# A change to a kernel

A Trainium2 kernel in Tile. Each change is traced through the code before it is run; then its result is given, and at the end why.

## The inputs

The reference program's inputs, by name, type and shape:

~~~text
x: float32 [8, 2048, 64]
adj: float32 [2048, 2048]
L0_gnn_H: float32 [2048, 64]
L0_gnn_W: float32 [64, 64]
L0_gnn_W_ind: float32 [64, 64]
L0_gnn_a_node: float32 [64]
L0_gnn_a_gn: float32 [64]
L0_gnn_a_ge: float32 [64]
L0_gnn_fcW: float32 [64, 128]
L0_gnn_fcb: float32 [128]
L0_gnn_av: float32 [128]
L1_gnn_W: float32 [64, 64]
L1_gnn_a: float32 [128, 1]
L2_gnn_intervention_value: float32 [1, 64]
L2_gnn_W1: float32 [64, 128]
L2_gnn_b1: float32 [64]
L2_gnn_W2: float32 [64, 64]
L2_gnn_b2: float32 [64]
L3_gnn_embedding: float32 [2048, 16]
L3_gnn_weight: float32 [16, 3, 64, 64]
L3_gnn_bias: float32 [16, 64]
~~~

## The kernel

This version passes the check below. Parts that the changes do not touch are left out, as marked.

~~~python
from contextlib import ExitStack
import concourse.bass as bass
import concourse.tile as tile
from concourse import mybir
from concourse._compat import with_exitstack
from concourse.masks import make_identity
FP = mybir.dt.float32
FR = mybir.dt.float32r
AF = mybir.ActivationFunctionType
OP = mybir.AluOpType
AX = mybir.AxisListType
PSUM = bass.MemoryType.PSUM
DRAM = bass.MemoryType.DRAM
P = 128
B, N, F = 8, 2048, 64
E = 64
NP = B // 2
NT = N // P
CW = 512
NCW = N // CW
# ... lines 21 to 24 left out
def cols(c, w=CW):
    return slice(c * w, (c + 1) * w)
# ... lines 27 to 32 left out
):
    nc = tc.nc
    mm = nc.tensor.matmul
    keep = ctx.enter_context(tc.tile_pool(name="keep", bufs=1))
    dram = ctx.enter_context(tc.tile_pool(name="dram", bufs=1, space=DRAM))
    x2_dram = dram.tile([NP, P, N], FP, name="x2_dram")
    ident = keep.tile([P, P], FP, name="ident")
    make_identity(nc, ident)
    ones = keep.tile([P, P], FP, name="ones")
# ... lines 42 to 44 left out
    avg = keep.tile([P, P], FP, name="avg")
# ... lines 46 to 49 left out
    eps = keep.tile([P, 1], FP, name="eps")
# ... lines 51 to 70 left out
    def layer_norm_relu(dst, src, ps, sb, c, tags=("lnc", "lnq")):
        s = cols(c)
        mean = ps.tile([P, CW], FP, tag="ln", name="mean")
        mm(mean, avg, src[:, s], start=True, stop=True)
        xc = sb.tile([P, CW], FP, tag=tags[0], name="xc")
# ... lines 76 to 78 left out
        var = ps.tile([P, CW], FP, tag="ln", name="var")
        mm(var, avg, q, start=True, stop=True)
        nc.scalar.activation(q, var, AF.Sqrt, bias=eps)
        nc.vector.reciprocal(q, q)
        nc.vector.scalar_tensor_tensor(dst[:, s], xc, 0.0, q, op0=OP.max, op1=OP.mult)
    def transpose_tiles(ps, tag, src, dst, g, copy):
        tp = ps.tile([P, 4, P], FP, tag=tag, name="tp")
# ... lines 86 to 90 left out
    xpool = xs.enter_context(tc.tile_pool(name="x", bufs=1))
    x = []
    for p in range(NP):
        xp = xpool.tile([P, N], FP, name=f"x{p}")
# ... lines 95 to 97 left out
    with ExitStack() as l0:
# ... lines 99 to 114 left out
        nc.vector.tensor_scalar(Av, ones, av, None, op0=OP.mult)
# ... lines 116 to 139 left out
        with ExitStack() as s0:
            ypool = s0.enter_context(tc.tile_pool(name="y", bufs=1))
            Y = ypool.tile([P, NT, NP, P], FP, name="Y")
            with ExitStack() as s1:
# ... lines 144 to 146 left out
                for p in range(NP):
                    hn = hp.tile([P, N], FP, tag="hn", name="hn")
                    for c in range(NCW):
# ... lines 150 to 153 left out
                        py = ps.tile([P, 4, P], FP, tag="yy", name="py", bufs=2)
# ... lines 155 to 158 left out
            sp = s0.enter_context(tc.tile_pool(name="stream", bufs=3))
            sb = s0.enter_context(tc.tile_pool(name="ind_sb", bufs=2))
            ps = s0.enter_context(tc.tile_pool(name="ind_ps", bufs=1, space=PSUM))
            for c in range(NCW):
                acc = [ps.tile([P, CW], FP, tag=f"acc{p}", name=f"acc{p}") for p in range(NP)]
                deg = ps.tile([P, CW], FP, tag="deg", name="deg", bufs=2)
                for g in range(4):
                    at = sp.tile([P, 4, CW], FP, tag="at", name="at")
# ... lines 167 to 187 left out
        with ExitStack() as s0:
# ... lines 189 to 201 left out
                    pa = ps.tile([P, CW], FP, tag="ps", name="pa")
# ... lines 203 to 217 left out
                    transpose_tiles(ps, "ps", hT[p], hN, g, nc.scalar.copy)
                    transpose_tiles(ps, "ps", al, alT, g, nc.vector.tensor_copy)
# ... lines 220 to 228 left out
            pe = ps.tile([P, 256], FP, tag="ps", name="pe")
# ... lines 230 to 235 left out
            pf = ps.tile([P, 2, 256], FP, tag="ps", name="pf")
# ... lines 237 to 240 left out
            pse = ps.tile([P, 2, B, 32], FP, tag="ps", name="pse")
# ... lines 242 to 245 left out
            for i in range(NT):
# ... lines 247 to 256 left out
                tp = ps.tile([P, NP, P], FP, tag="pc", name="tpc")
# ... lines 258 to 262 left out
        with ExitStack() as s0:
            HW = N // 2
# ... lines 265 to 281 left out
            def add(p, c0, acc, b, ep, pick, th, hd):
# ... lines 283 to 301 left out
            for p in range(NP):
                for hf in range(2):
                    c0 = hf * HW
                    acc = ps.tile([P, HW], FP, tag="acc", name="acc")
                    pend = None
                    for b2 in range(2):
# ... lines 308 to 315 left out
                        for ep in range(32):
                            if ep % 4 == 0:
                                pick = picks(b2, ep)
                            now = mix(b, ep, pick[:, ep % 4, :], h2, hg)
# ... lines 320 to 341 left out
    with ExitStack() as l1:
# ... lines 343 to 365 left out
                    transpose_tiles(ps, "tp", hT[p], hN[:, :, p, :], c, nc.vector.tensor_copy)
# ... lines 367 to 369 left out
        with ExitStack() as s0:
# ... lines 371 to 388 left out
            def attend(i0, b, zs):
# ... lines 390 to 392 left out
                for g in range(NT // 2):
                    tp = ps.tile([P, 2, 2, P], FP, tag="tp", name="tp")
# ... lines 395 to 407 left out
                nc.vector.scalar_tensor_tensor(eh, eh, -1.0, oh, op0=OP.add, op1=OP.max)
                nc.vector.tensor_add(xh, xh, eh)
                if b2:
                    nc.sync.dma_start(out=x2_dram[p, :, s], in_=x[p][:, s])
            pend = None
            for ig in range(NCW):
                negs = []
                for k in range(4):
                    i = 4 * ig + k
                    neg = npool.tile([P, N], FP, tag="neg", name="neg")
                    nc.sync.dma_start(out=neg, in_=t["adj"][i * P : (i + 1) * P, :])
                    nc.vector.tensor_scalar(neg, neg, 0.5, NEG, op0=OP.is_le, op1=OP.mult)
                    negs.append(neg)
                for b in range(B):
                    p, b2 = b // 2, b % 2
                    sd = ps.tile([P, N], FP, tag="sd", name="sd", bufs=1)
                    for c in range(NCW):
                        mm(sd[:, cols(c)], A_dst[b2], hT[p][:, cols(c)], start=True, stop=True)
                    for w in range(2):
                        i0 = 4 * ig + 2 * w
                        now = [logits(b, i0 + k, sd, negs[2 * w + k]) for k in range(2)]
                        if pend is not None:
                            attend(*pend)
                        for z, mx in now:
                            softmax(z, mx)
                        pend = (i0, b, [z for z, _ in now])
            attend(*pend)
    xs.close()
    w2 = ctx.enter_context(tc.tile_pool(name="w2", bufs=1))
    aT = []
    for m in range(NT):
        a = w2.tile([P, N], FP, name=f"aT{m}")
        (nc.sync if m % 2 else nc.scalar).dma_start(out=a, in_=t["adjT"][m * P : (m + 1) * P, :])
        aT.append(a)
    W1v = block_diag(w2, t["L2_gnn_W1T"][0:F, :], "W1v")
    W1e = block_diag(w2, t["L2_gnn_W1T"][F : 2 * F, :], "W1e")
    W2 = block_diag(w2, t["L2_gnn_W2T"], "W2")
    b1 = column(w2, t["L2_gnn_b1"], "b1")
    b2c = column(w2, t["L2_gnn_b2"], "b2c")
# ... lines 447 to 454 left out
    with ExitStack() as s0:
        sb = s0.enter_context(tc.tile_pool(name="b3_sb", bufs=1))
        ps = s0.enter_context(tc.tile_pool(name="b3_ps", bufs=2, space=PSUM))
        embT = sb.tile([D3, N], FP, name="embT")
# ... lines 459 to 467 left out
    sb = ctx.enter_context(tc.tile_pool(name="p_sb", bufs=2))
    ps = ctx.enter_context(tc.tile_pool(name="p_ps", bufs=2, space=PSUM))
    def spread(vN, c):
        pe = ps.tile([P, CW], FP, tag="ln", name="pe")
        for m in range(NT):
            mm(pe, vN[:, m, :], aT[m][:, cols(c)], start=m == 0, stop=m == NT - 1)
        return pe
    for p in range(NP):
        xp = sb.tile([P, N], FP, tag="xp", name="xp", bufs=1)
        nc.sync.dma_start(out=xp, in_=x2_dram[p])
        v = sb.tile([P, N], FP, tag="v", name="v", bufs=1)
        vN = sb.tile([P, NT, P], FP, tag="vN", name="vN")
        for c in range(NCW):
            layer_norm_relu(v, xp, ps, sb, c, ("ca", "cb"))
            if c == 0:
                nc.vector.tensor_copy(v[:, 0:1], ivc)
            transpose_tiles(ps, "tp", v, vN, c, nc.scalar.copy)
        for step in range(3):
            last = step == 2
            if not last:
                vN2 = sb.tile([P, NT, P], FP, tag="vN", name="vN")
            for c in range(NCW):
                pe = spread(vN, c)
                ef = sb.tile([P, CW], FP, tag="ca", name="ef")
                nc.vector.tensor_copy(ef, pe)
                ph = ps.tile([P, CW], FP, tag="tp", name="ph")
                mm(ph, W1v, v[:, cols(c)], start=True, stop=False)
                mm(ph, W1e, ef, start=False, stop=True)
                hh = sb.tile([P, CW], FP, tag="cb", name="hh")
                nc.scalar.activation(hh, ph, AF.Relu, bias=b1)
                pv = ps.tile([P, CW], FP, tag="tp", name="pv")
                mm(pv, W2, hh, start=True, stop=True)
                if last:
                    nc.vector.scalar_tensor_tensor(
                        xp[:, cols(c)], pv, b2c, xp[:, cols(c)], op0=OP.add, op1=OP.add
                    )
                else:
                    nc.scalar.activation(v[:, cols(c)], pv, AF.Identity, bias=b2c)
                    transpose_tiles(ps, "tp", v, vN2, c, nc.vector.tensor_copy)
            if not last:
                vN = vN2
        z = sb.tile([P, N], FP, tag="v", name="z", bufs=1)
        zN = sb.tile([P, NT, P], FP, tag="vN", name="zN")
        for c in range(NCW):
            layer_norm_relu(z, xp, ps, sb, c, ("ca", "cb"))
            transpose_tiles(ps, "tp", z, zN, c, nc.scalar.copy)
        y1 = sb.tile([P, N], FP, tag="y1", name="y1", bufs=1)
        yN = sb.tile([P, NT, P], FP, tag="vN", name="yN")
        for c in range(NCW):
            nc.vector.tensor_copy(y1[:, cols(c)], spread(zN, c))
            transpose_tiles(ps, "tp", y1, yN, c, nc.scalar.copy)
        for c in range(NCW):
            pe = spread(yN, c)
            y2 = sb.tile([P, CW], FP, tag="ca", name="y2")
            nc.vector.scalar_tensor_tensor(y2, pe, 2.0, z[:, cols(c)], op0=OP.mult, op1=OP.subtract)
            ot = sb.tile([P, 2, 4, F], FP, tag="cb", name="ot")
            for k in range(4):
                i = 4 * c + k
                ns = slice(i * P, (i + 1) * P)
                px = ps.tile([P, P], FP, tag="tp", name="px")
                nc.tensor.transpose(px, xp[:, ns], ident)
                for h in range(2):
                    u = ps.tile([P, D3, F], FP, tag="u", name="u")
                    uf = u.rearrange("p d o -> p (d o)")
                    for kk, src in enumerate((z[:, ns], y1[:, ns], y2[:, k * P : (k + 1) * P])):
                        for w in range(2):
                            mm(
                                uf[:, cols(w)], src[half(h), :], W3[half(h), kk, cols(w)],
                                start=kk == 0, stop=kk == 2,
                            )
                    pr = sb.tile([P, D3, F], FP, tag="pr", name="pr")
                    nc.vector.tensor_tensor(pr, u, emb[:, i, :, None].to_broadcast([P, D3, F]), op=OP.mult)
                    oo = ot[:, h, k, :]
                    nc.vector.tensor_reduce(oo, pr.rearrange("p d o -> p o d"), AX.X, OP.add)
                    nc.vector.tensor_add(oo, oo, bias3[:, i, :])
                    nc.vector.tensor_add(oo, oo, px[:, half(h)])
            for h in range(2):
                nc.sync.dma_start(
                    out=out[2 * p + h, cols(c), :].rearrange("(k p) f -> p k f", p=P), in_=ot[:, h]
                )
SLOTS, NB = 512, 4
HN = N // 2
LN_EXP = "natural_log_exp_and_others"
# ... lines 551 to 557 stand in the diff
        nc.vector.memset(self.ones, 1.0)
        self.avg = pool.tile([P, P], FP, name="avg_f")
        nc.vector.memset(self.avg, 0.0)
        for b2 in range(2):
            nc.vector.memset(self.avg[half(b2), half(b2)], 1.0 / F)
        self.eps = pool.tile([P, 1], FP, name="eps_f")
        nc.vector.memset(self.eps, EPS)
        self.wide = pool.tile([P, P], FP, name="wide")
        nc.vector.memset(self.wide, 0.0)
        for q in range(4):
            nc.vector.memset(self.wide[32 * q : 32 * q + 32, half(q % 2)], 1.0 / 32)
        self.W1x = pool.tile([P, P + 4], FP, name="W1x")
        for k in ("W1v", "W1e", "W2", "Wvc", "Wec", "cb"):
            setattr(self, k, pool.tile([P, P], FP, name=f"{k}_f"))
        for k in ("b1", "b2c", "ivc", "b1c"):
            setattr(self, k, pool.tile([P, 1], FP, name=f"{k}_f"))
        self.bad = pool.tile([P, 7 + NT * NCW], FP, name="bad")
        nc.vector.memset(self.bad, 0.0)
    def adj_rows(self, m, s):
        return self.t["adjT"][m * P : (m + 1) * P, s].bitcast(FR)
    def column(self, pool, src, name):
        c = pool.tile([P, 1], FP, name=name)
        for b2 in range(2):
            self.nc.sync.dma_start(out=c[half(b2), :], in_=src)
        return c
    def block_diag(self, pool, src, name):
        return self.block_diag_in(pool.tile([P, P], FP, name=name), src)
    def block_diag_in(self, w, src):
        self.nc.vector.memset(w, 0.0)
        for b2 in range(2):
            self.nc.sync.dma_start(out=w[half(b2), half(b2)], in_=src)
# ... lines 589 to 602 left out
    def layer2_weights(self, pool, ps):
        nc, t, mm = self.nc, self.t, self.nc.tensor.matmul
        self.block_diag_in(self.W1v, t["L2_gnn_W1T"][0:F, :])
        self.block_diag_in(self.W1e, t["L2_gnn_W1T"][F : 2 * F, :])
        self.block_diag_in(self.W2, t["L2_gnn_W2T"])
        W2n = self.block_diag(pool, t["L2_gnn_W2"], "W2n")
        for dst, src in ((self.b1, "b1"), (self.b2c, "b2"), (self.ivc, "intervention_value")):
            for b2 in range(2):
                nc.sync.dma_start(out=dst[half(b2), :], in_=t[f"L2_gnn_{src}"])
        for dst, w in ((self.Wvc, self.W1v), (self.Wec, self.W1e)):
            pw = ps.tile([P, P], FP, tag="yy", name="pw2")
            mm(pw, W2n, w, start=True, stop=True)
            nc.vector.tensor_copy(dst, pw)
        pw = ps.tile([P, 1], FP, tag="yy", name="pwc")
        mm(pw, self.W1v, self.b2c, start=True, stop=True)
        nc.vector.tensor_add(self.b1c, pw, self.b1)
        r = pool.tile([P, P], FP, name="b2r")
        for h in range(2):
            nc.vector.tensor_scalar(r[:, half(h)], self.ones, self.b2c, None, op0=OP.mult)
# ... lines 622 to 631 stand in the diff
        nc.vector.tensor_sub(xc, src, mean)
        nc.scalar.activation(q, xc, AF.Square)
        yield
        for c in range(n):
            mm(var[:, cols(c)], self.avg, q[:, cols(c)], start=True, stop=True)
        nc.scalar.activation(q, var, AF.Ln, bias=self.eps)
        nc.scalar.activation(q, q, AF.Exp, scale=-0.5)
        nc.vector.scalar_tensor_tensor(dst, xc, 0.0, q, op0=OP.max, op1=OP.mult)
        yield
    def norm(self, *tiles):
        for _ in self.norm_steps(*tiles):
            pass
def layer0(kit, hn, x1_dram, open_early, late_tile, between):
    tc, nc, t = kit.tc, kit.nc, kit.t
    mm = nc.tensor.matmul
    ident, ones, bad = kit.ident, kit.ones, kit.bad
    ctx = ExitStack()
    w0 = ctx.enter_context(tc.tile_pool(name="v0", bufs=1, reuse_waits="tile"))
    dram = ctx.enter_context(tc.tile_pool(name="h_dram", bufs=1, space=DRAM))
    hi_dram = dram.tile([NT, P, B * F + 2 * B], FP, name="hi_dram")
    lo_dram = dram.tile([NT, P, B * F + 2 * B], FP, name="lo_dram")
    ind_dram = dram.tile([NP, P, N], FP, name="ind_dram")
# ... lines 654 to 660 left out
    lst = sP.enter_context(tc.tile_pool(name="list", bufs=1, reuse_waits="tile"))
    Q = lst.tile([P, NT, 2, E], FR, name="Q")
    slot = lst.tile([P, SLOTS], FP, name="slot")
    mid = lst.tile([P, NT], FP, name="mid")
    width = lst.tile([P, NT], FP, name="width")
    tab = lst.tile([P, B, F], FR, name="tab")
    ntab = lst.tile([P, B, F], FR, name="ntab")
    etab = lst.tile([P, 2 * B], FR, name="etab")
    rden = lst.tile([P, NT, B], FP, name="rden")
    def features(i):
        hi = lst.tile([P, B * F + 2 * B], FR, tag="hhi", name="hhi", bufs=3)
        lo = lst.tile([P, B * F + 2 * B], FR, tag="hlo", name="hlo", bufs=3)
        nc.gpsimd.dma_start(out=hi, in_=hi_dram[i].bitcast(FR))
        nc.gpsimd.dma_start(out=lo, in_=lo_dram[i].bitcast(FR))
        return hi, lo
    with ExitStack() as sA:
        ypool = sA.enter_context(tc.tile_pool(name="yf", bufs=1, reuse_waits="tile"))
        M = ypool.tile([P, NT, 2, E], FP, name="M")
        MT = ypool.tile([E, N], FP, name="MT")
# ... lines 680 to 683 left out
        Y = [ypool.tile([P, NT, NP, P], FR, name=f"Y{k}") for k in range(2)]
        def weights(pool, ps):
# ... lines 686 to 697 left out
            nc.vector.tensor_scalar(Av, ones, av, None, op0=OP.mult)
# ... lines 699 to 702 left out
        def pairs(pool, ps):
# ... lines 704 to 720 left out
            for g in range(2):
                pr = ps.tile([P, 8, E], FP, tag="yy", name="pr")
                for k in range(8):
                    i = 8 * g + k
                    mm(pr[:, k, :], MT[:, i * P : (i + 1) * P], tri[0:E, 0:E], start=True, stop=True)
                nc.vector.tensor_copy(rank[:, 8 * g : 8 * g + 8, :], pr)
# ... lines 727 to 731 left out
            nc.vector.tensor_tensor(rank, rank, first[:, :, None].to_broadcast([P, NT, E]), op=OP.add)
            nc.vector.tensor_tensor(rank, rank, M[:, :, 0, :], op=OP.mult)
            for h in range(2):
                nc.vector.tensor_scalar(Q[:, :, h, :], rank, -1.0, None, op0=OP.add)
            nc.vector.tensor_tensor(mid, first, past, op=OP.add)
            nc.vector.tensor_scalar(mid, mid, -0.5, 0.5, op0=OP.mult, op1=OP.add)
            nc.vector.tensor_scalar(width, deg, 0.5, None, op0=OP.mult)
            lo = pool.tile([P, NT], FP, name="bad_t")
            nc.vector.tensor_reduce(bad[:, 0:1], deg, AX.X, OP.min)
            nc.vector.tensor_scalar(bad[:, 0:1], bad[:, 0:1], 0.5, None, op0=OP.is_lt)
            nc.vector.tensor_scalar(lo, past, SLOTS + 0.5, None, op0=OP.is_gt)
            nc.vector.tensor_reduce(bad[:, 1:2], lo, AX.X, OP.max)
            nc.vector.tensor_reduce(bad[0:E, 2:3], MT, AX.X, OP.max)
            nc.vector.tensor_scalar(bad[0:E, 2:3], bad[0:E, 2:3], 0.5, None, op0=OP.is_lt)
        with ExitStack() as s1:
# ... lines 747 to 750 left out
            for p in range(NP):
                for hf in range(2):
# ... lines 753 to 756 left out
                    mean = ps.tile([P, HN], FP, tag="mean", name="mean", bufs=1)
                    var = ps.tile([P, HN], FP, tag="var", name="var")
                    xc = sb.tile([P, HN], FP, tag="xc", name="xc")
                    q = sb.tile([P, HN], FP, tag="q", name="q")
                    kit.norm(hn[p][:, s], x, mean, var, xc, q)
                    for c in (2 * hf, 2 * hf + 1):
                        py = ps.tile([P, 4, P], FP, tag="yy", name="py")
                        for k in range(4):
                            m = 4 * c + k
                            mm(py[:, k, :], hn[p][:, m * P : (m + 1) * P], W_ind, start=True, stop=True)
                        yh = Y[0][:, 4 * c : 4 * c + 4, p, :]
                        nc.scalar.copy(yh, py)
                        nc.vector.tensor_tensor(Y[1][:, 4 * c : 4 * c + 4, p, :], py, yh.bitcast(FP), op=OP.subtract)
# ... lines 770 to 776 left out
        with ExitStack() as s1:
            sp = s1.enter_context(tc.tile_pool(name="streamf", bufs=6, reuse_waits="tile"))
# ... lines 779 to 783 left out
            BF_ = B * F
# ... lines 785 to 787 left out
            def industry(c):
                acc = [ps.tile([P, CW], FP, tag=f"acc{p}", name=f"acc{p}") for p in range(NP)]
                ds = sb.tile([P, 2, CW], FR, tag="ds", name="ds")
                for g in range(NT // 2):
                    at = sp.tile([P, 2, CW], FR, tag="at", name="at")
# ... lines 793 to 820 left out
            def members(i):
                held = []
                def begin():
                    hi = sb.tile([P, BF_ + 2 * B], FR, tag="hi", name="hi")
                    lo = sb.tile([P, BF_ + 2 * B], FR, tag="lo", name="lo")
# ... lines 826 to 831 left out
                def part(j):
                    hi, lo, es, hs = held
# ... lines 834 to 854 left out
                def end():
                    hi, lo, es, hs = held
# ... lines 857 to 947 left out
    with ExitStack() as s0:
        hot = s0.enter_context(tc.tile_pool(name="s_hot", bufs=2, reuse_waits="tile"))
        sb = s0.enter_context(tc.tile_pool(name="s_sb", bufs=2, reuse_waits="tile"))
        ps = s0.enter_context(tc.tile_pool(name="s_ps", bufs=1, space=PSUM, reuse_waits="tile"))
        def begin(i):
            hi, lo = loaded.pop(0)
# ... lines 954 to 957 left out
            px = ps.tile([P, SLOTS], FP, tag="px", name="px", bufs=2)
# ... lines 959 to 961 left out
            pt = ps.tile([P, NB, P], FP, tag="px", name="pts", bufs=2)
# ... lines 963 to 966 left out
            pm = ps.tile([P, NB, 2 * B], FP, tag="px", name="pm", bufs=2)
            for k in range(NB):
                ks = slice(k * P, (k + 1) * P)
# ... lines 970 to 972 left out
            be = sb.tile([P, NB, B], FP, tag="be", name="be")
# ... lines 974 to 977 left out
        def pairs_of(i, k, pg, hi, lo, sT, oT, S, be, wt):
            ks = slice(k * P, (k + 1) * P)
# ... lines 980 to 999 left out
            pt = ps.tile([P, NP, P], FP, tag="px", name="ptg", bufs=2)
# ... lines 1001 to 1005 left out
        now = begin(0)
        late = None
        for i in range(NT):
            pg = ps.tile([P, B, F], FP, tag="pg", name="pgs")
            todo = []
            for k in range(NB):
                todo.append(pairs_of(i, k, pg, *now))
                if k == 1 and i + 1 < NT:
                    after = begin(i + 1)
# ... lines 1015 to 1023 left out
            now = after
# ... lines 1025 to 1028 left out
    with ExitStack() as s0:
        io = s0.enter_context(tc.tile_pool(name="o_io", bufs=7, reuse_waits="tile"))
        sb = s0.enter_context(tc.tile_pool(name="o_sb", bufs=2, reuse_waits="tile"))
        ps = s0.enter_context(tc.tile_pool(name="o_ps", bufs=2, space=PSUM, reuse_waits="tile"))
# ... lines 1033 to 1073 left out
        for p in range(NP):
            for c in range(NCW):
# ... lines 1076 to 1078 left out
                if NCW + 2 < p * NCW + c:
                    next(next_, None)
                if len(behind) > 2:
                    finish()
                if NCW + 2 < p * NCW + c:
                    next(next_, None)
        xs.append(inputs(*behind[-1][0:2]))
        for _ in next_:
            pass
        while behind:
# ... lines 1089 to 1091 left out
class Layer1:
    def __init__(self, kit, x1_dram, x2_dram):
        tc, nc, t = kit.tc, kit.nc, kit.t
        self.kit, self.x1_dram, self.x2_dram = kit, x1_dram, x2_dram
        self.turn = 0
        self.l1 = l1 = ExitStack()
        dram = l1.enter_context(tc.tile_pool(name="r_dram", bufs=1, space=DRAM))
        self.r_dram = dram.tile([NP, 2, N], FP, name="r_dram")
        self.sb = sb = l1.enter_context(tc.tile_pool(name="l1_sb", bufs=2, side="right", reuse_waits="tile"))
        self.R = l1.enter_context(tc.tile_pool(name="l1_R", bufs=2, side="right", reuse_waits="tile"))
        self.ps = ps = l1.enter_context(tc.tile_pool(name="l1_ps", bufs=1, space=PSUM, reuse_waits="tile"))
    def neighbours(self, p):
        return [r for r in self.neighbour_steps(p)][-1]
    def neighbour_steps(self, p):
        kit, sb, ps, Wx = self.kit, self.sb, self.ps, self.kit.W1x
        tc, nc = kit.tc, kit.nc
        mm = nc.tensor.matmul
# ... lines 1109 to 1113 left out
        for c in range(NCW):
            x = sb.tile([P, CW], FP, tag="x", name="x1", bufs=1)
            nc.sync.dma_start(out=x, in_=x1_dram[p, :, cols(c)])
            mean = ps.tile([P, CW], FP, tag="ln", name="mean")
            var = ps.tile([P, CW], FP, tag="ln", name="var")
            xc = sb.tile([P, CW], FP, tag="xc", name="xc")
            q = sb.tile([P, CW], FP, tag="q", name="q", bufs=1)
            hn = xc
            for _ in kit.norm_steps(hn, x, mean, var, xc, q):
                yield
            for g in range(2):
                ms = slice(4 * c + 2 * g, 4 * c + 2 * g + 2)
# ... lines 1126 to 1129 left out
                nc.scalar.activation(vd[:, ms, :], ph[:, :, P : P + 2], AF.Exp, scale=0.2)
                nc.vector.tensor_copy(sc[:, ms, :], ph[:, :, P:])
                nc.vector.tensor_tensor(
                    hS[:, ms, :].rearrange("p t (b f) -> p t b f", b=2),
                    ph[:, :, 0:P].rearrange("p t (b f) -> p t b f", b=2),
                    vd[:, ms, :, None].to_broadcast([P, 2, 2, F]), op=OP.mult,
                )
        yield
        nc.scalar.activation(wd, sc[:, :, 0:2], AF.Exp, scale=0.8)
        rs = sb.tile([P, 2, NT], FP, tag="rs", name="rs", bufs=1)
        nc.scalar.activation(rs, sc[:, :, 2:4].rearrange("p t b -> p b t"), AF.Exp, scale=-0.8)
        pr = ps.tile([2 * NT, P], FP, tag="h", name="pr")
        nc.tensor.transpose(pr, rs.rearrange("p b t -> p (b t)"), kit.ident)
        rr = sb.tile([2 * NT, P], FP, tag="rr", name="rr", bufs=1)
        nc.vector.tensor_copy(rr, pr)
        nc.sync.dma_start(out=r_dram[p].rearrange("b (t n) -> (b t) n", n=P), in_=rr)
        self.first = [self.scores(p, 0, b2) for b2 in range(2)] if p == 0 else None
        for b2, r in enumerate(self.first or ()):
            for k in range(2):
                pb = ps.tile([P, 4, P], FP, tag=("ln", "h")[k], name="pb1")
                for j in range(4):
                    one = rs[:, b2, 4 * k + j : 4 * k + j + 1]
                    mm(pb[:, j, :], one.to_broadcast([P, P]), kit.ident, start=True, stop=True)
                nc.scalar.copy(r[:, cols(k)], pb.rearrange("p k n -> p (k n)"))
        yield hS, vd, wd
    def scores(self, p, hf, b2):
        self.turn += 1
        r = (self.sb2 if self.turn % 3 == 0 else self.R).tile([P, HN], FP, tag="R", name="R", bufs=2 - (self.turn % 3 == 0))
        if p == hf == 0:
            return r
        self.kit.nc.sync.dma_start(out=r, in_=self.r_dram[p, b2 : b2 + 1, cols(hf, HN)].to_broadcast([P, HN]))
        return r
    def attend(self, aT, p, hS, vd, wd, hf):
        kit, sb, ps, wide = self.kit, self.sb2, self.ps2, self.kit.wide
        tc, nc = kit.tc, kit.nc
        mm = nc.tensor.matmul
        x1_dram, x2_dram, r_dram = self.x1_dram, self.x2_dram, self.r_dram
# ... lines 1167 to 1169 left out
        x = sb.tile([P, HN], FP, tag="xr", name="xr", bufs=1)
# ... lines 1171 to 1185 left out
        for m in range(NT):
            pts = []
            for b2 in range(2):
                pt = self.pt.tile([P, HN], FP, tag="pt", name="pt")
                nc.vector.scalar_tensor_tensor(
                    pt, R[b2], wd[:, m, b2 : b2 + 1], aT[m][:, s].bitcast(FP), op0=OP.max, op1=OP.mult
                )
                pts.append(pt)
            for f in (features, sums)[:: -1 if m % 2 else 1]:
                f(m, pts)
        ds = self.sb.tile([P, CW], FP, tag="xc", name="ds")
        nc.vector.tensor_scalar_max(ds, dn, 1e-30)
        den = sb.tile([P, HN], FP, tag="den", name="den", bufs=1)
        for k in range(2):
            pr = ps.tile([P, CW], FP, tag="r", name="prd", bufs=1)
            mm(pr, wide[half(k), :], ds[half(k), :], start=True, stop=True)
            nc.scalar.activation(den[:, cols(k)], pr, AF.Ln)
        nc.scalar.activation(den, den, AF.Exp, scale=-1.0)
# ... lines 1204 to 1206 left out
        nc.vector.tensor_scalar(e, r, 0.0, None, op0=OP.min)
        nc.scalar.activation(e, e, AF.Exp)
        nc.vector.scalar_tensor_tensor(e, e, -1.0, r, op0=OP.add, op1=OP.max)
        nc.vector.tensor_add(x, x, e)
        nc.gpsimd.dma_start(out=x2_dram[p, :, s], in_=x)
    def run(self, aT, now):
        kit, l1 = self.kit, self.l1
        tc, nc = kit.tc, kit.nc
        self.pt = l1.enter_context(tc.tile_pool(name="att_pt", bufs=5, reuse_waits="tile"))
        self.sb2 = sb = l1.enter_context(tc.tile_pool(name="att_sb", bufs=2, reuse_waits="tile"))
        self.ps2 = l1.enter_context(tc.tile_pool(name="att_ps", bufs=2, space=PSUM, reuse_waits="tile"))
        kit.use_ln_exp()
        for p in range(NP):
            self.attend(aT, p, *now, 0)
            if p + 1 < NP:
                after = self.neighbours(p + 1)
# ... lines 1223 to 1246 stand in the diff
                return
            m, h = todo.pop(0)
            a = fin.tile([P, CW], FP, tag="x", name="raw")
            nc.sync.dma_start(out=a, in_=t["adjT"][m * P : (m + 1) * P, cols(h)])
            k = 7 + NCW * m + h
# ... lines 1252 to 1265 stand in the diff
        for k in range(4):
# ... lines 1267 to 1307 stand in the diff
    emb = w2.tile([P, NT, D3], FP, name="embf")
# ... lines 1309 to 1375 stand in the diff
                            a, u[h], emb[:, i, 8 * w : 8 * w + 8, None].to_broadcast([P, 8, F]), op=OP.mult
                        )
                        if w:
# ... lines 1379 to 1384 stand in the diff
                    nc.vector.tensor_add(fold[:, h], pr[h][:, 0:4, :], pr[h][:, 4:8, :])
                nc.gpsimd.tensor_add(fold[:, :, 0:2, :], fold[:, :, 0:2, :], fold[:, :, 2:4, :])
                nc.gpsimd.tensor_add(ot, fold[:, :, 0, :], fold[:, :, 1, :])
                nc.gpsimd.tensor_add(ot, ot, xs)
                nc.sync.dma_start(
# ... lines 1390 to 1397 stand in the diff
    ctx: ExitStack,
    tc: tile.TileContext,
    t: dict,
    out: bass.AP,
):
    nc = tc.nc
    flags = ctx.enter_context(tc.tile_pool(name="flags", bufs=1))
    flag = flags.tile([1, 1], mybir.dt.int32, name="flag")
    with ExitStack() as s:
        keep = s.enter_context(tc.tile_pool(name="keep_f", bufs=1))
        dram = s.enter_context(tc.tile_pool(name="x_dram", bufs=1, space=DRAM))
        x1, x2, x3 = (dram.tile([NP, P, N], FP, name=f"xd{k}") for k in (1, 2, 3))
        kit = Kit(tc, t, keep)
        kit.bias_dram = dram.tile([P, N], FP, name="bias_dram")
        low = s.enter_context(tc.tile_pool(name="hn_f", bufs=1, reuse_waits="tile"))
        hn = [low.tile([P, N], FP, tag=f"hn{p}", name=f"hn{p}") for p in range(NP)]
        aT, ahead = [None] * NT, []
        def load(m, a):
            nc.gpsimd.dma_start(out=a, in_=kit.adj_rows(m, slice(0, N)))
            aT[m] = a
        def early():
            high = s.enter_context(tc.tile_pool(name="adj_f", bufs=1, side="right", reuse_waits="tile"))
            return lambda m: m < NT - NP and load(m, high.tile([P, N], FR, name=f"aT{m}"))
        def late_tile(p):
            load(NT - NP + p, low.tile([P, N], FR, tag=f"hn{p}", name=f"aTl{p}"))
        def between(_):
            one = Layer1(kit, x1, x2)
            ahead.append(one)
            def steps():
                for r in one.neighbour_steps(0):
                    yield
                ahead.append(r)
            return steps()
        layer0(kit, hn, x1, early, late_tile, between)
        ahead[0].run(aT, ahead[1])
        layers23(kit, aT, x2, x3, out)
        ps = s.enter_context(tc.tile_pool(name="flag_ps", bufs=1, space=PSUM))
        nc.vector.tensor_reduce(kit.bad[:, 0:1], kit.bad, AX.X, OP.add)
        pb = ps.tile([F, 1], FP, name="pbad")
        nc.tensor.matmul(pb, kit.ones, kit.bad[:, 0:1], start=True, stop=True)
# ... lines 1438 to 1440 left out
def layout(inputs):
    import numpy as np
    a = {k: np.asarray(v) for k, v in inputs.items()}
    g = {
        "xT": a["x"].transpose(0, 2, 1).reshape(NP, P, N),
# ... lines 1446 to 1462 left out
def kernel(**inputs):
    import concourse.bacc as bacc
    from concourse.bass_utils import run_bass_kernel_spmd
# ... lines 1466 to 1470 left out
    out = nc.dram_tensor("out", (B, N, F), FP, kind="ExternalOutput").ap()
# ... lines 1472 to 1475 left out
~~~

## The check

Each version is built for the chip and then run in the instruction-level simulator with its race detector on. The run must end, and the outputs must be finite and agree with the reference within bounds. A version can fail by a data race, a semaphore race, a deadlock, NaN or inf, wrong values, a read of memory that it has not written, or a refusal by the build. The simulator fills memory that was never written with NaN and refuses most reads of bytes that still belong to an earlier tile. Tile gives a tile its slot at its first write; tiles of one tag take their slots in the order in which the code first writes them, while other ready work may be reordered; a deadlock over slots is found when the kernel is built.

## Change 1, to the kernel above

~~~diff
--- before.py
+++ after.py
@@ -551,7 +551,7 @@
 class Kit:
     def __init__(self, tc, t, pool):
         nc = self.nc = tc.nc
-        self.tc, self.t = tc, t
+        self.tc, self.t, self.strict = tc, t, False
         self.ident = pool.tile([P, P], FP, name="ident_f")
         make_identity(nc, self.ident)
         self.ones = pool.tile([P, F], FP, name="ones_f")
@@ -622,10 +622,18 @@
         pw = ps.tile([P, P], FP, tag="yy", name="pwb")
         mm(pw, r, self.W1e, start=True, stop=True)
         nc.vector.tensor_copy(self.cb, pw)
+    def mm(self, *args, **kw):
+        one = self.nc.tensor.matmul(*args, **kw)
+        if self.strict:
+            self.tc.keep_in_program_order(one)
+    def turn(self, dst, src):
+        one = self.nc.tensor.transpose(dst, src, self.ident)
+        if self.strict:
+            self.tc.keep_in_program_order(one)
     def use_ln_exp(self):
         self.tc.keep_in_program_order(self.nc.scalar.preload_act_table_set(LN_EXP))
     def norm_steps(self, dst, src, mean, var, xc, q):
-        nc, mm = self.nc, self.nc.tensor.matmul
+        nc, mm = self.nc, self.mm
         n = dst.shape[-1] // CW
         for c in range(n):
             mm(mean[:, cols(c)], self.avg, src[:, cols(c)], start=True, stop=True)
@@ -1223,24 +1231,41 @@
             self.attend(aT, p, *now, 1)
             now = after
         l1.close()
+class Weave:
+    def __init__(self):
+        self.now, self.chains = 0.0, []
+    def start(self, chain):
+        self.chains.append([self.now + next(chain), chain])
+    def step(self, c):
+        d = next(c[1], None)
+        if d is None:
+            self.chains.remove(c)
+        else:
+            c[0] = self.now + d
+    def passed(self, us):
+        self.now += us
+        for c in list(self.chains):
+            if c[0] <= self.now:
+                self.step(c)
+    def until(self, there):
+        while not there():
+            c = min(self.chains, key=lambda c: c[0])
+            self.now = max(self.now, c[0])
+            self.step(c)
 def layers23(kit, aT, x2_dram, x3_dram, out):
-    tc, nc, t = kit.tc, kit.nc, kit.t
-    mm = nc.tensor.matmul
-    ident, ones = kit.ident, kit.ones
+    tc, nc, t, mm = kit.tc, kit.nc, kit.t, kit.mm
     ctx = ExitStack()
     W1v, W1e, W2, Wvc, Wec, cb = kit.W1v, kit.W1e, kit.W2, kit.Wvc, kit.Wec, kit.cb
     b1, b2c, ivc, b1c = kit.b1, kit.b2c, kit.ivc, kit.b1c
     K3, D3 = 3, 16
+    LAST = NCW - 1
     fin = ctx.enter_context(tc.tile_pool(name="f_in", bufs=2, reuse_waits="tile"))
     w2 = ctx.enter_context(tc.tile_pool(name="w2f", bufs=1, reuse_waits="tile"))
     sb = ctx.enter_context(tc.tile_pool(name="f_sb", bufs=2, reuse_waits="tile"))
     ps = ctx.enter_context(tc.tile_pool(name="f_ps", bufs=2, space=PSUM, reuse_waits="tile"))
-    def norm(dst, src, xc=None):
-        mean = ps.tile([P, CW], FP, tag="tp", name="mean")
-        var = ps.tile([P, CW], FP, tag="tp", name="var")
-        xc = fin.tile([P, CW], FP, tag="ca", name="xc") if xc is None else xc
-        q = fin.tile([P, CW], FP, tag="q", name="q", bufs=1)
-        kit.norm(dst, src, mean, var, xc, q)
+    weave = Weave()
+    todo = [(m, h) for m in range(NT) for h in range(NCW)]
+    v = fin.tile([P, N], FP, name="v", bufs=1)
     def check(n):
         for _ in range(n):
             if not todo:
@@ -1252,14 +1277,9 @@
             nc.vector.scalar_tensor_tensor(
                 a, a, 0.5, a, op0=OP.is_gt, op1=OP.not_equal, accum_out=kit.bad[:, k : k + 1]
             )
-    todo = [(m, h) for m in range(NT) for h in range(NCW)]
-    def parts(lent=None):
-        if lent:
-            return tuple(sb.tile([P, 4, P], FR, tag=lent[0], name=n, bufs=lent[1]) for n in ("hi", "lo"))
-        return (
-            sb.tile([P, 4, P], FR, tag="hi", name="hi", bufs=6),
-            sb.tile([P, 4, P], FR, tag="lo", name="lo", bufs=6),
-        )
+    def parts(lent):
+        tags = (lent, lent) if lent else (("hi", 6), ("lo", 6))
+        return [sb.tile([P, 4, P], FR, tag=g, name=n, bufs=k) for n, (g, k) in zip(("hi", "lo"), tags)]
     LENT = (None, None, ("fold", 2), ("pr", 3))
     def moved(v, c, W, bias, lent=None):
         py = ps.tile([P, 4, P], FP, tag="tp", name="py")
@@ -1267,41 +1287,69 @@
             m = 4 * c + k
             mm(py[:, k, :], v[:, m * P : (m + 1) * P], W, start=True, stop=True)
         hi, lo = parts(lent)
-        if bias is None:
-            nc.scalar.copy(hi, py)
-            nc.vector.tensor_tensor(lo, py, hi.bitcast(FP), op=OP.subtract)
-        else:
+        if bias is not None:
             yb = fin.tile([P, 4, P], FP, tag="ca", name="yb")
             nc.vector.tensor_tensor(yb, py, bias[:, None, :].to_broadcast([P, 4, P]), op=OP.add)
-            nc.scalar.copy(hi, yb)
-            nc.vector.tensor_tensor(lo, yb, hi.bitcast(FP), op=OP.subtract)
+            py = yb
+        nc.scalar.copy(hi, py)
+        nc.vector.tensor_tensor(lo, py, hi.bitcast(FP), op=OP.subtract)
         return hi, lo
     def turned(v, c, lent=None):
         tp = ps.tile([P, 4, P], FP, tag="tp", name="tp")
         for k in range(4):
             m = 4 * c + k
-            nc.tensor.transpose(tp[:, k, :], v[:, m * P : (m + 1) * P], ident)
+            kit.turn(tp[:, k, :], v[:, m * P : (m + 1) * P])
         hi, lo = parts(lent)
         nc.scalar.copy(hi, tp)
         nc.vector.tensor_tensor(lo, tp, hi.bitcast(FP), op=OP.subtract)
         return hi, lo
-    def spread(acc, y, c, start):
-        for m in range(NT):
-            for part in y[m // 4]:
-                mm(acc, part[:, m % 4, :], aT[m][:, cols(c)], start=start, stop=m == NT - 1 and part is y[m // 4][1])
+    def normed(dst, src, tags, xc=None):
+        mean, var = (ps.tile([P, CW], FP, tag=g, name=n) for g, n in zip(tags, ("mean", "var")))
+        xc = fin.tile([P, CW], FP, tag="ca", name="xc") if xc is None else xc
+        q = fin.tile([P, CW], FP, tag="q", name="q", bufs=1)
+        for _ in kit.norm_steps(dst, src, mean, var, xc, q):
+            yield 3.5
+    def spread(acc, y, c, start, ms):
+        for m in ms:
+            weave.until(lambda: y[m // 4] is not None)
+            for h, part in enumerate(y[m // 4]):
+                mm(acc, part[:, m % 4, :], aT[m][:, cols(c)], start=start, stop=m == NT - 1 and h == 1)
                 start = False
-    v = fin.tile([P, N], FP, name="v", bufs=1)
-    def enter(p, c, at=None):
-        xp = fin.tile([P, CW], FP, tag="x", name="xp") if at is None else at[:, cols(0)]
-        nc.sync.dma_start(out=xp, in_=x2_dram[p, :, cols(c)])
-        if at is not None:
-            norm(at[:, cols(1)], xp, at[:, cols(1)])
-            return moved(at, 1, W1e, None)
-        norm(v[:, cols(c)], xp)
+            weave.passed(0.47)
+    def load(dst, src, c):
+        nc.sync.dma_start(out=dst, in_=src[:, cols(c)])
+        return dst
+    def chunk_of(src, c):
+        return load(fin.tile([P, CW], FP, tag="x", name="xp"), src, c)
+    def enter(p, c, y, xp, at=None):
+        yield 0.0
+        src, k = (v, c) if at is None else (at, 1)
+        yield from normed(src[:, cols(k)], xp, ("acc", "acc"), at if at is None else at[:, cols(k)])
         if c == 0:
             nc.vector.tensor_copy(v[:, 0:1], ivc)
-        return moved(v, c, W1e, None)
-    y = [enter(0, c) for c in range(NCW)]
+        y[c] = moved(src, k, W1e, None)
+    def carry(c, step, yn):
+        yield 1.4
+        yn[c] = moved(v, c, Wec, cb, None if step else LENT[c])
+    def leave(p, c, xp, yn):
+        yield 1.4
+        pv = ps.tile([P, CW], FP, tag="tp", name="pv")
+        mm(pv, W2, v[:, cols(c)], start=True, stop=True)
+        nc.vector.scalar_tensor_tensor(xp, pv, b2c, xp, op0=OP.add, op1=OP.add)
+        bq = load(sb.tile([P, CW], FP, tag="pr", name="bq", bufs=3), kit.bias_dram, c)
+        nc.gpsimd.tensor_add(bq, bq, xp)
+        nc.sync.dma_start(out=x3_dram[p, :, cols(c)], in_=bq)
+        yield 1.8
+        yield from normed(v[:, cols(c)], xp, ("u0", "u1"))
+        yn[c] = turned(v, c, LENT[c])
+    def again(y1, c, yn):
+        yield 1.4
+        yn[c] = turned(y1, c)
+    kit.strict = True
+    y = [None] * NCW
+    for c in range(NCW):
+        weave.start(enter(0, c, y, chunk_of(x2_dram[0], c)))
+    weave.until(lambda: not weave.chains)
     W3 = w2.tile([P, K3, D3 * F], FP, name="W3f")
     for h in range(2):
         nc.sync.dma_start(out=W3[half(h)], in_=t["L3_gnn_weight"])
@@ -1309,67 +1357,65 @@
     nc.sync.dma_start(out=emb, in_=t["L3_gnn_embedding"].rearrange("(t p) d -> p t d", p=P))
     nc.vector.tensor_sub(W3[:, 0, :], W3[:, 0, :], W3[:, 2, :])
     nc.vector.tensor_scalar(W3[:, 2, :], W3[:, 2, :], 2.0, None, op0=OP.mult)
+    every = range(NT)
     for p in range(NP):
         for step in range(3):
-            yn = []
+            yn = [None] * NCW
             for c in range(NCW):
                 acc = ps.tile([P, CW], FP, tag="acc", name="acc")
                 if step < 2:
                     check(2)
+                else:
+                    xp = chunk_of(x2_dram[p], c)
                 mm(acc, Wvc if step else W1v, v[:, cols(c)], start=True, stop=False)
-                spread(acc, y, c, False)
+                weave.passed(0.93)
+                spread(acc, y, c, False, every)
                 nc.scalar.activation(v[:, cols(c)], acc, AF.Relu, bias=b1c if step else b1)
-                if step < 2:
-                    yn.append(moved(v, c, Wec, cb, None if step else LENT[c]))
-                    continue
-                pv = ps.tile([P, CW], FP, tag="tp", name="pv")
-                mm(pv, W2, v[:, cols(c)], start=True, stop=True)
-                xp = fin.tile([P, CW], FP, tag="x", name="xq")
-                nc.sync.dma_start(out=xp, in_=x2_dram[p, :, cols(c)])
-                nc.vector.scalar_tensor_tensor(xp, pv, b2c, xp, op0=OP.add, op1=OP.add)
-                bq = sb.tile([P, CW], FP, tag="pr", name="bq", bufs=3)
-                nc.sync.dma_start(out=bq, in_=kit.bias_dram[:, cols(c)])
-                nc.gpsimd.tensor_add(bq, bq, xp)
-                nc.sync.dma_start(out=x3_dram[p, :, cols(c)], in_=bq)
-                norm(v[:, cols(c)], xp)
-                yn.append(turned(v, c, LENT[c]))
+                weave.start(carry(c, step, yn) if step < 2 else leave(p, c, xp, yn))
             y = yn
         y1 = sb.tile([P, N], FP, tag="y1", name="y1", bufs=1)
-        yn, after = [], []
+        yn, after = [None] * NCW, [None] * NCW
+        two = [ps.tile([P, CW], FP, tag="acc", name="acc") for c in range(2)]
+        for ms in (range(0, 8), range(8, 12), range(12, NT)):
+            for c in range(2):
+                spread(two[c], y, c, 0 in ms, ms)
+                if NT - 1 in ms:
+                    nc.scalar.copy(y1[:, cols(c)], two[c])
+                    weave.start(again(y1, c, yn))
+        for c in range(2, NCW):
+            acc = ps.tile([P, CW], FP, tag="acc", name="acc")
+            spread(acc, y, c, True, every)
+            nc.scalar.copy(y1[:, cols(c)], acc)
+            weave.start(again(y1, c, yn))
         for c in range(NCW):
+            xr = chunk_of(x3_dram[p], c)
             acc = ps.tile([P, CW], FP, tag="acc", name="acc")
-            spread(acc, y, c, True)
-            nc.scalar.copy(y1[:, cols(c)], acc)
-            yn.append(turned(y1, c))
-        for c in range(NCW):
-            acc = ps.tile([P, CW], FP, tag="acc", name="acc")
-            spread(acc, yn, c, True)
+            if c > 0 and p + 1 < NP:
+                xp = chunk_of(x2_dram[p + 1], c - 1)
+            spread(acc, yn, c, True, every)
             y2 = fin.tile([P, CW], FP, tag="ca", name="y2")
             nc.scalar.copy(y2, acc)
-            xp = fin.tile([P, CW], FP, tag="x", name="xr")
-            nc.sync.dma_start(out=xp, in_=x3_dram[p, :, cols(c)])
             if c > 0 and p + 1 < NP:
-                after.append(enter(p + 1, c - 1))
-                if c == NCW - 1:
-                    after.append(enter(p + 1, c, y1))
+                weave.start(enter(p + 1, c - 1, after, xp))
+                if c == LAST:
+                    weave.start(enter(p + 1, c, after, load(y1[:, cols(0)], x2_dram[p + 1], c), y1))
             for k in range(4):
                 i = 4 * c + k
                 ns, ks = slice(i * P, (i + 1) * P), slice(k * P, (k + 1) * P)
                 px = ps.tile([P, P], FP, tag="tp", name="px")
-                nc.tensor.transpose(px, xp[:, ks], ident)
+                kit.turn(px, xr[:, ks])
                 xs = sb.tile([P, 2, F], FP, tag="xs", name="xs", bufs=1)
                 nc.scalar.copy(xs.rearrange("p h f -> p (h f)"), px)
+                weave.passed(0.27)
                 pr = []
                 for w in range(2):
                     u = [ps.tile([P, 8, F], FP, tag=f"u{h}", name=f"u{h}") for h in range(2)]
                     for kk, src in enumerate((v[:, ns], y1[:, ns], y2[:, ks])):
                         for h in range(2):
-                            one = mm(
+                            mm(
                                 u[h].rearrange("p d o -> p (d o)"), src[half(h), :], W3[half(h), kk, cols(w)],
                                 start=kk == 0, stop=kk == 2,
                             )
-                            if kk or h:
-                                tc.keep_in_program_order(one)
                     for h in range(2):
                         a = sb.tile([P, 8, F], FP, tag="pr", name="pr", bufs=3)
                         nc.vector.tensor_tensor(
@@ -1379,6 +1425,7 @@
                             nc.vector.tensor_add(pr[h], pr[h], a)
                         else:
                             pr.append(a)
+                    weave.passed(2.8)
                 fold = sb.tile([P, 2, 4, F], FP, tag="fold", name="fold")
                 ot = sb.tile([P, 2, F], FP, tag="ot", name="ot", bufs=1)
                 for h in range(2):
@@ -1390,8 +1437,10 @@
                     out=out[2 * p : 2 * p + 2, ns, :].rearrange("h p f -> p h f"), in_=ot
                 )
         if p + 1 < NP:
-            nc.scalar.copy(v[:, cols(NCW - 1)], y1[:, cols(1)])
+            weave.until(lambda: None not in after)
+            nc.scalar.copy(v[:, cols(LAST)], y1[:, cols(1)])
         y = after
+    kit.strict = False
     ctx.close()
 @with_exitstack
 def four_layers(
~~~

### Trace

1. The diff, in order.
 - `Kit.__init__`: adds `self.strict`, a Python flag.
 - `Kit.mm`, `Kit.turn`: matmul and transpose, passed to `keep_in_program_order` when strict. `norm_steps` now uses `self.mm`.
 - `Weave`: a trace-time queue of generators; touches no memory.
 - `layers23` head: `norm` removed, `v` and `todo` moved up, `LAST` added.
 - `parts`, `moved`, `turned`: same tags hi, lo, fold, pr, tp, ca.
 - `normed`: mean and var in caller-named PSUM tags, `xc` in tag ca, `q` in tag q.
 - `spread`, `load`, `chunk_of`, `enter`, `carry`, `leave`, `again`: chains over tags x, acc, tp, u0, u1, ca, q, pr, hi, lo, fold.
 - Entry: four `enter` chains for p = 0, drained by `weave.until`.
 - Main loop: chains replace straight-line calls; two acc tiles are interleaved; the output loop gains `passed`.

2. Names and operands. `Kit.turn` is a method of `Kit`; the integer `self.turn` belongs to `Layer1`, so there is no clash. `Kit.mm` returns nothing, and the only caller that used a result (`one = mm(`) is removed. `parts(("fold", 2))` gives `tags = (lent, lent)`, which unpacks to g = "fold", k = 2, as the old code had. `load(dst, x2_dram[0], c)` slices a [128, 2048] source to 512 columns into a [128, 512] tile. All legal.

3. PSUM space. Tags of `f_ps` after the change are acc, tp, u0 and u1, with `bufs=2` each. Every tile is at most 2 KiB per partition, so the total is 8 banks, exactly what the Trainium skill (PSUM page) gives. The old mean and var sat in tp, and acc, u0 and u1 were in use before, so no tag is new.

4. Chain timing at entry. `start` runs `next(chain)`, and `enter` yields 0.0 first, so all four entries are `[0.0, chain]` with nothing computed. Before that, each `chunk_of` has issued a load. `until` takes `min(self.chains, key=...)`; ties go to the first. Trip 1: chain 0 advances to the first yield inside `norm_steps` and gets time 3.5. Trip 2: chain 1 is at 0.0, the minimum. Trips 3 and 4: chains 2 and 3. Only trip 5 returns to chain 0.
 Traced order is therefore:
 - chain 0: `mm(mean0)`, `tensor_sub(xc0)`, Square into q0
 - chain 1: mean1, xc1, q1
 - chain 2: mean2, xc2, q2
 - chain 3: mean3, xc3, q3
 - chain 0: `mm(var0)`, Ln, Exp, `scalar_tensor_tensor(dst, xc, 0.0, q, ...)`
 - then chains 1, 2, 3 likewise.

5. Does tag x (2 slots) block? Loads x0, x1 take slots; x2 needs x0 released. The readers of x0 are `mm(mean0)` and `tensor_sub(xc0)`; neither waits for x2. x3 follows x1 in the same way. This tag drains while mean0 and mean1 proceed.

6. Does tag q (1 slot) block? q1's first write needs q0 released, which needs chain 0's `scalar_tensor_tensor`, hence var0. Square of q1 waits; Square is not an input of mean2 or mean3. By itself this closes, provided var0 can run.

7. Can var0 run? `enter` passes `("acc", "acc")`, so both tiles use acc, with two slots. First writes in code order: mean0, mean1, mean2, mean3, var0. Slots:
 - mean0 takes slot 0, mean1 slot 1.
 - `tensor_sub(xc0, src, mean0)` frees slot 0, `tensor_sub(xc1, ...)` frees slot 1.
 - mean2 and mean3 take those two slots.
 - var0 needs mean2 or mean3 released.
 The sole reader of mean2 is `nc.vector.tensor_sub(xc, src, mean)` for xc2; for mean3 it is that of xc3.

8. Can xc2 be written? In `normed`, `xc = fin.tile([P, CW], FP, tag="ca", name="xc") if xc is None else xc`. `enter` passes `at`, which is None here, so xc comes from ca. `fin` has `bufs=2` and the call gives no override: two slots, held by xc0 and xc1. xc0's last reader is chain 0's `scalar_tensor_tensor`, which reads q after Ln of var0. xc1's last reader needs var1, which comes after var0 in the same tag. So xc2 waits for var0 or var1, and xc3 comes behind xc2.
 The cycle: var0 waits for an acc slot, held by mean2 and mean3; these wait for xc2 or xc3; those wait for a ca slot, held by xc0 and xc1; these wait for var0 and var1.

9. Could reordering escape it? Moving `mm(var0)` before `mm(mean2)` would, but the tiles share tag acc and are first written in code order. In addition `kit.strict = True` stands before the loop, so those matmuls are also kept in program order. Nothing else frees an acc or ca slot: no earlier tile of these tags exists in these pools, and yb in `moved` is only created after a chain's second yield. The printed lines of `norm_steps` are contiguous from `mm(mean...)` to the second yield, so no hidden line drops xc or mean earlier.

10. Remaining places, briefly. Output loop, c = 3: two `enter` chains overlap, first writes meanA, meanB, varA, varB. The second chain's xc is `y1[:, cols(1)]`, not ca, so meanB is released without a ca slot, and varA finds room. For c = 1 and 2 one chain needs about 7 µs, while the k loop passes 4 × 5.87 = 23.5, so each finishes in its own trip.
 The x tag there: xr1 and xp0 both have their readers traced before xr2's matmuls. The load of `y1[:, cols(0)]` overwrites columns last read in trip c = 0. These close.

11. Weighing. The cycle of steps 7 and 8 rests on slot counts and code order alone, at the first use of the new chains, so it holds on every schedule. No space, operand or ordering fault was found that would come ahead of it. The forecast is a slot deadlock, expected to show when the kernel is built.

Verdict before the run: it deadlocks (chance of passing: 4 in 100).

### Result

The version deadlocked.

~~~text
DeadlockException: Deadlock detected!
Tile q_6278 (needed by I-6281, InstActivation from kernel.py::641) is waiting for a slot of tag 'q' (without tag= or offset=, a tile's tag is its name) of pool 'f_in' (bufs=1); all of that tag's slots are held by q_6271.
Tile raw_6357 (needed by I-6358, InstDMACopy from kernel.py::1275) is waiting for a slot of tag 'x' of pool 'f_in' (bufs=2); all of that tag's slots are held by xp_6264, xp_6266.
Tile xc_6284 (needed by I-6287, InstTensorTensor from kernel.py::640) is waiting for a slot of tag 'ca' of pool 'f_in' (bufs=2); all of that tag's slots are held by xc_6270, xc_6277.
Tile var_6269 (needed by I-6296, InstMatmult from kernel.py::626) is waiting for a slot of tag 'acc' of pool 'f_ps' (bufs=2); all of that tag's slots are held by mean_6282, mean_6289.
If the tiles on a line above must be live at the same time, raise bufs= for their tag or give some of them another tag.
  line 1521, in kernel: with tile.TileContext(nc) as tc:
~~~

## Trying a fix

Steps 7 and 8 found it: `var_6269` is chain 0's, `mean_6282` and `mean_6289` are those of chains 2 and 3, `xc_6284` is chain 2's behind `xc_6270` and `xc_6277`. Only two entry chains may overlap, matching both two-slot tags; the output loop already keeps this.

~~~diff
--- before.py
+++ after.py
@@ -1349,4 +1349,5 @@
     y = [None] * NCW
     for c in range(NCW):
+        weave.until(lambda: len(weave.chains) < 2)
         weave.start(enter(0, c, y, chunk_of(x2_dram[0], c)))
     weave.until(lambda: not weave.chains)
~~~

Chains 0 and 1 trace mean, mean, var, var and both finish before mean2, so each `acc` and `ca` slot is freed by work that needs no later tile. `q` keeps one slot: the second Square waits while Ln and Exp of the first must pass it, which reordering allows. No space is added. The later chains, by count, stay within two `x`, two `ca` and six `hi` slots; a fault there, hidden so far, is the main risk. Chance of passing: 83 in 100.

The patched version passed the check.

The run confirms that two entry chains at a time build and compute correct values; nothing was run on a chip. The patch cures the fault and gives up the overlap of four. "Only two entry chains may overlap" is too strict: by slot counts, three also close, since var0 can take the slot that mean1 frees. Nothing tested the output loop alone, and no other place shows a need for mending.

## Why change 1 failed

The deciding rule is that a tile takes its slot at its first write, with tiles of a tag in code order, not in the order of the `tile()` calls. The check text gives it, and the message bears it out. Before the change, `norm` was called straight through for each chunk, so a chain's last `scalar_tensor_tensor` was traced before the next chunk's mean.

On a chip. The build stops while the instructions are being ordered, so no program exists and nothing reaches a chip.

The trace in hindsight. The forecast was right, by the true cause. Steps 4, 7 and 8 decided it.

Step 9 has a false remark: yb "is only created after a chain's second yield". `enter` passes `None` as bias, so it creates no yb, and its `moved` runs after a third yield; yb comes from `carry`, after its only yield. The cycle does not depend on this.

Step 6's condition held: tag q closes provided var0 can run. In the failing run it could not; in the patched version the second chain's Square still shares the one slot, and the run passes. Step 10's closures of the output loop were not reached by the failing run; the patched version leaves that loop as it was and passes, which agrees with them. No verdict step rested on left-out lines.

To carry over. When straight-line stages become interleaved chains that share tags, list the first writes per tag in traced order. Check that early-stage tiles do not fill every slot of a tag ahead of a later-stage tile when their release needs a slot held by chains that can finish only with that later-stage tile.
